# Two-layer block: state-space convolution, quantized projection, LoRA projection, gated expert projection

A Trainium2 kernel in raw Bass, and a series of changes to it. Each change is traced through the code, then its result is given.

The kernel programs five engine queues by hand inside one `nc.Block`, and every dependency between them is a semaphore increment and a wait. Layer 0 runs 16 groups of four heads, in which TensorE convolves with Toeplitz tiles and multiplies one-hot codes by table parts to decode the quantized weights, and then forms the products for four chunks of 512 tokens. Layer 1 stores each chunk of `act` in `x1_store`, multiplies high and low float32r splits of weights and activations, adds a LoRA term and writes the result back into `mid`. The last stage brings `L1_ffn_W` through `w2_rows` into `w_hi` and `w_lo` and computes gate weights for the low-rank experts. It then reloads the residual into `mid`, adds it in `ffn`, transposes the rows and stores them.

## The inputs

The reference program's inputs, by name, type and shape:

~~~text
x: float32 [32, 64, 1024]
itok_B_8_3872: int32 [32]
itok_B_14_62: int32 [32]
L0_cond_log_dt: float32 [64]
L0_cond_C: float32 [64, 64, 2]
L0_cond_log_A_real: float32 [64, 64]
L0_cond_A_imag: float32 [64, 64]
L0_cond_D: float32 [64]
L0_ffn_qweight: int32 [8, 1024, 32]
L0_ffn_lut4: float32 [1024, 16]
L0_ffn_lut8: float32 [1024, 256]
L0_ffn_bias: float32 [1024]
L1_cond_W: float32 [1024, 1024]
L1_cond_b: float32 [1024]
L1_cond_lora_A: float32 [64, 1024, 16]
L1_cond_lora_B: float32 [64, 1024, 16]
L1_ffn_W: float32 [1024, 1024]
L1_ffn_b: float32 [1024]
L1_ffn_A: float32 [1024, 32]
L1_ffn_Bmat: float32 [32, 1024]
L1_ffn_LiMEs: float32 [8, 32]
~~~

## The kernel

This version passes the check below. Parts that the changes do not touch are left out, as marked.

~~~python
from contextlib import ExitStack
import numpy as np
import concourse.bass as bass
from concourse import mybir
F32 = mybir.dt.float32
BF16 = mybir.dt.bfloat16
F32R = mybir.dt.float32r
I32 = mybir.dt.int32
I16 = mybir.dt.int16
U8 = mybir.dt.uint8
ALU = mybir.AluOpType
ACT = mybir.ActivationFunctionType
AX = mybir.AxisListType
P = 128
B, H, L = 32, 64, 1024
T = B * H
KC = L // P
N = 64
NQ = H // 4
TC = 512
NCH = T // TC
R0, R1_, E = 16, 32, 8
BC = TC // H
EST_T = 64.0
LORA_SCALE = 2.0
DELTA_SCALE = 0.5
TWO_PI = 6.283185
MAGIC = 12582912.0
KPAD = P + L
A17 = 17
LW = 3 * A17 + 1
SPLITS = ((0, 3), (3, 6), (6, 8))
NPAIR = 4
# ... lines 34 to 50 left out
def build_kernel(nc, a, out):
    k_pad = nc.dram_tensor("k_pad", (H, KPAD), F32).ap()
    code_lo = nc.dram_tensor("code_lo", (L, L), U8).ap()
    lut_parts = nc.dram_tensor("lut_parts", (L, 16 * LW), BF16).ap()
    x1_store = nc.dram_tensor("x1_store", (NCH, P, KC, TC), F32).ap()
    high_rows = nc.dram_tensor("high_rows", (T,), U8).ap()
    ctx = ExitStack()
    with ctx:
        ctx.enter_context(nc.allow_non_contiguous_dma(reason="biases and the skip weights: a few KB, once"))
        def sb(name, shape, dt):
            return ctx.enter_context(nc.sbuf_tensor(name, shape, dt))
        def sem(name):
            return ctx.enter_context(nc.semaphore(name))
# ... lines 64 to 75 left out
        with ExitStack() as layer0:
            w01 = layer0.enter_context(nc.sbuf_tensor("w01", [P, 2 * KC * L], F32))
            w2 = layer0.enter_context(nc.sbuf_tensor("w2", [P, KC * L], F32))
        hi_lo = sb("hi_lo", [P, 2 * KC * L], F32R)
        w_low = sb("w_low", [P, KC * L], F32R)
        ps = ctx.enter_context(nc.psum_tensor("ps", [P, 8, 512], F32))
        ident = cst[:, C_ID:C_ID + P]
        def cc(at, n=1):
            at = at if at < C_LORA else at - 512
            return cst[:, at:at + n]
# ... lines 86 to 127 left out
        w1t = w2[:, :].rearrange("p (k o) -> p k o", k=KC)
        mid = act[:, :, 0:T]
        w_hi = hi_lo[:, 0:KC * L].rearrange("p (k o) -> p k o", k=KC)
        w_lo = w_low[:, :].rearrange("p (k o) -> p k o", k=KC)
# ... lines 132 to 152 left out
        rows_out = tail.rearrange("p (t two) l -> p t two l", two=2)
        cst_in = sem("cst_in"); ssm_in = sem("ssm_in"); q_loaded = sem("q_loaded"); lut_loaded = sem("lut_loaded")
        len_in = sem("len_in"); d_in = sem("d_in"); bias_in = sem("bias_in")
        held = sem("held")
        dve = sem("dve"); pool = sem("pool")
        act_id = sem("act_id"); act_dup = sem("act_dup"); act_ex = sem("act_ex"); act_big = sem("act_big")
        act_code = sem("act_code"); pool_pow = sem("pool_pow"); pool_parts = sem("pool_parts"); act_shift = sem("act_shift")
        act_lo = sem("act_lo"); code_t_ready = sem("code_t_ready")
        dve_lo = sem("dve_lo"); dve_ssm = sem("dve_ssm"); dve_k = sem("dve_k")
        pe_dup = sem("pe_dup"); pe_code = sem("pe_code"); pe_k = sem("pe_k")
        masks_ready = sem("masks_ready"); p_ready = sem("p_ready"); qc_ready = sem("qc_ready")
        k_stored = sem("k_stored"); lo_stored = sem("lo_stored"); parts_stored = sem("parts_stored")
        xq_in = sem("xq_in"); toe_hi_in = sem("toe_hi_in"); toe_lo_in = sem("toe_lo_in"); conv_hi = sem("conv_hi"); rep_in = [sem("rep_in0"), sem("rep_in1")]; lp_in = sem("lp_in")
        xm_done = sem("xm_done"); lb_done = sem("lb_done"); oh_done = sem("oh_done")
        px_full = sem("px_full"); px_free = sem("px_free"); conv_done = sem("conv_done"); ys_done = sem("ys_done")
        sq_done = sem("sq_done"); unit_done = sem("unit_done");
        mux = [sem("mux%d" % n) for n in range(4)]; mux_free = sem("mux_free"); bits_done = sem("bits_done")
        high_done = sem("high_done"); high_out = sem("high_out"); high_in = sem("high_in"); xr_in = sem("xr_in")
        l0_full = sem("l0_full"); l0_free = sem("l0_free"); l0_sel = sem("l0_sel"); l0_pick = sem("l0_pick"); xt_full = sem("xt_full")
        xres_full = sem("xres_full"); w1_in = sem("w1_in"); w1_full = sem("w1_full"); w1_free = sem("w1_free")
        x1_out = sem("x1_out"); x1_in = sem("x1_in"); x_used = sem("x_used"); w_split = sem("w_split")
        split_hi = sem("split_hi"); split_lo = sem("split_lo"); w_rounded = sem("w_rounded")
        ids_in = sem("ids_in"); aw_in = sem("aw_in"); lmask_in = sem("lmask_in"); la_in = sem("la_in"); lbn_in = sem("lbn_in")
        aw_full = sem("aw_full"); aw_done = sem("aw_done"); bt_full = sem("bt_full"); bt_done = sem("bt_done")
        in_full = sem("in_full"); in_done = sem("in_done"); c_full = sem("c_full"); c_free = sem("c_free")
        zh_full = sem("zh_full"); zh_done = sem("zh_done")
        g_full = sem("g_full"); g_dve = sem("g_dve"); g_act = sem("g_act"); w2_in = [sem("w2_in%d" % n) for n in range(5)]
        w2_full = sem("w2_full"); w2_free = sem("w2_free"); bm_in = sem("bm_in")
        f_full = sem("f_full"); f_free = sem("f_free"); st_used = sem("st_used"); row_free = sem("row_free")
        out_done = sem("out_done")
        block = ctx.enter_context(nc.Block())
        @block.sync
        def _(sp):
            sp.dma_start(cst[:, 0:P], a["cst"][:, 0:P]).then_inc(cst_in, 16)
            sp.dma_start(cst[:, P:C_END - 512], a["cst"][:, 640:C_END]).then_inc(cst_in, 16)
            for b in range(8):
                sp.dma_start(q_in[:, :, b, :], a["L0_ffn_qweight"][b].rearrange("(o p) w -> p o w", p=P)
                             ).then_inc(q_loaded, 16)
            sp.dma_start(ids[:, :], a["itok_B_14_62"].rearrange("(one b) -> one b", one=1)).then_inc(ids_in, 16)
# ... lines 192 to 211 left out
            toe_src = bass.AP(k_pad.tensor, 1, [[4 * KPAD, NQ], [1, P], [KPAD, 4], [1, L]])
            with sp.Fori(0, NQ) as q:
                sp.wait_ge(xm_done, q + 1)
                for hh in range(4):
                    sp.dma_start(xq[32 * hh:32 * hh + 32], x_h[bass.ds(q * 4 + hh, 1)].rearrange("h b l -> (h b) l")
                                 ).then_inc(xq_in, 16)
                sp.wait_ge(lo_stored, 16)
                for half in range(2):
                    sp.wait_ge(oh_done, q * 4 + 2 * half + 2)
                    sp.sem_inc(held, 1)
                    for g in range(4):
                        sp.dma_start(rep[half][:, g // 2, (g % 2) * L:(g % 2 + 1) * L],
                                     lo_rep[bass.ds(q, 1), 4 * half + g]
                                     ).then_inc(rep_in[half], 16)
                sp.wait_ge(parts_stored, 16)
                sp.wait_ge(lb_done, q * 4 + 4)
                sp.sem_inc(held, 1)
                sp.dma_start(lp, lp_src[bass.ds(q, 1)]).then_inc(lp_in, 16)
                sp.wait_ge(k_stored, 80)
                for part, sem_in, used in ((1, toe_hi_in, conv_hi), (0, toe_lo_in, conv_done)):
                    sp.wait_ge(used, q + 1)
                    for hh in range(4):
                        sp.dma_start(toe[:, hh, 512 * part:512 * part + 512],
                                     toe_src[bass.ds(q, 1), :, hh, 512 * part:512 * part + 512]).then_inc(sem_in, 16)
            sp.wait_ge(high_done, 1)
            for hh in range(4):
# ... lines 238 to 243 left out
            x_rows = a["x"].rearrange("b h l -> (b h) l").rearrange("(c t p) l -> c p t l", c=NCH, p=P)
            with sp.Fori(0, NCH) as c:
                sp.wait_ge(xt_full, c * 8 + 8)
                sp.dma_start(xrow, x_rows[bass.ds(c, 1)]).then_inc(xr_in, 16)
                for s in range(2):
                    sp.wait_ge(w1_full, c * 4 + 2 * s + 2)
                    sp.dma_start(w_in, a["L1_cond_W"].rearrange("(n p) i -> n p i", p=P)[bass.ds(c * 2 + s, 1)]
                                 ).then_inc(w1_in, 16)
            sp.wait_ge(w1_full, 4 * NCH + 2)
            sp.wait_ge(ids_in, 16)
            lora_a = a["L1_cond_lora_A"].rearrange("n (k p) r -> n p k r", p=P)
            lora_b = a["L1_cond_lora_B"].rearrange("n (k p) r -> n p k r", p=P)
            with sp.Fori(0, NCH) as c:
                sp.wait_ge(l0_free, c * 8 + 10)
                sp.dma_start(x1_store[bass.ds(c, 1)].rearrange("c p k t -> (c p) k t"),
                             act[:, :, bass.ds(c * TC, TC)]).then_inc(x1_out, 16)
                sp.wait_ge(in_full, c + 1)
                who = []
                for n in range(BC):
                    who.append(sp.value_load(ids[0:1, bass.ds(c * BC + n, 1)], min_val=0, max_val=63))
                    sp.dma_start(la[:, :, R0 * n:R0 * n + R0], lora_a[bass.ds(who[n], 1)]).then_inc(la_in, 16)
                sp.wait_ge(xt_full, 8 * NCH + 8)
                sp.wait_ge(in_done, c + 1)
                sp.sem_inc(held, 1)
                sp.dma_start(lmask, a["cst"][:, C_LORA:C_LORA + TC]).then_inc(lmask_in, 16)
                sp.wait_ge(bt_full, c * 2 + 2)
                for n in range(BC):
                    sp.dma_start(lbn[:, :, R0 * n:R0 * n + R0], lora_b[bass.ds(who[n], 1)]).then_inc(lbn_in, 16)
            for n in range(KC):
                if n == 0:
                    sp.wait_ge(l0_free, 8 * NCH + 2)
                if n == 4:
                    sp.wait_ge(in_full, NCH + 1)
                if n >= 5:
                    sp.wait_ge(w2_full, 2 * n - 8)
                sp.dma_start(w_in2[n % 5], a["L1_ffn_W"][P * n:P * n + P, :].rearrange("p (b l) -> p b l", b=2)
                             ).then_inc(w2_in[n % 5], 16)
                if n == 4:
                    sp.wait_ge(c_full, 8 * NCH)
                    sp.wait_ge(zh_full, NCH)
                    sp.dma_start(bm, a["L1_ffn_Bmat"]).then_inc(bm_in, 16)
            o_rows = out.rearrange("b h l -> (b h) l").rearrange("(c t p) (two l) -> c p t two l", c=NCH, p=P, two=2)
            sp.wait_ge(x1_out, 16 * NCH)
            with sp.Fori(0, NCH) as c:
                sp.wait_ge(split_lo, c * 8 + 8 * NCH + 8)
                sp.dma_start(mid[:, :, bass.ds(c * TC, TC)], x1_store[bass.ds(c, 1)].rearrange("c p k t -> (c p) k t")
                             ).then_inc(x1_in, 16)
                sp.wait_ge(row_free, c * 8 + 12)
                for t in range(4):
                    sp.dma_start(o_rows[bass.ds(c, 1), :, t], rows_out[:, t]).then_inc(out_done, 16)
            sp.wait_ge(out_done, 64 * NCH + 64)
        @block.gpsimd
        def _(pl):
            pl.sem_inc(xm_done, 1)
            pl.sem_inc(lb_done, 4)
            pl.memset(zeros, 0.0).then_inc(pool, 1)
            pl.memset(d_col, 0.0).then_inc(pool, 1)
            pl.memset(small[:, 8:136], 1.0).then_inc(pool, 1)
            pl.memset(small[0:R1_, 3:4], 0.0).then_inc(pool, 1)
            pl.wait_ge(pool, 4)
            for hh in range(4):
                pl.dma_start(d_col[32 * hh:32 * hh + 1, :],
                             a["L0_cond_D"].rearrange("(q hh) -> hh q", hh=4)[hh:hh + 1, :]).then_inc(d_in, 16)
            def over(row, ramp):
                return sm[:, row].unsqueeze(2).broadcast_to([P, H, 32]), ramp.unsqueeze(1).broadcast_to([P, H, 32])
            pl.wait_ge(cst_in, 32)
            pl.wait_ge(dve_ssm, 1)
            pl.tensor_tensor(tp[0], *over(3, cc(C_R32, 32)), ALU.mult).then_inc(pool_pow, 1)
            pl.tensor_tensor(tp[1], *over(3, cc(C_R1, 32)), ALU.mult).then_inc(pool_pow, 1)
            pl.wait_ge(lut_loaded, 32)
            lut_t = lut_in.rearrange("p o a b -> p o b a")
            count = [4]
            def link(*instructions):
                for ins in instructions:
                    ins.then_inc(pool, 1)
                count[0] += len(instructions)
                pl.wait_ge(pool, count[0])
            link(pl.memset(parts[:, :, :, 3 * A17:LW], 0.0))
            for part in range(3):
                high_part, low_part = (parts[:, :, :, A17 * part:A17 * part + 16],
                                       parts[:, :, :, A17 * part + 16:A17 * part + 17])
                link(pl.tensor_copy(high_part, lut_t), pl.tensor_copy(low_part, lut4_in.unsqueeze(3)))
                if part < 2:
                    link(pl.tensor_tensor(lut_t, lut_t, high_part, ALU.subtract),
                         pl.tensor_tensor(lut4_in.unsqueeze(3), lut4_in.unsqueeze(3), low_part, ALU.subtract))
            pl.sem_inc(pool_parts, 1)
            pl.wait_ge(act_big, 5)
            pl.tensor_tensor(tp[4], tp[4], tp[1], ALU.mult).then_inc(qc_ready, 1)
            pl.wait_ge(masks_ready, 1)
            pl.wait_ge(aw_full, 1)
            with pl.Fori(0, NQ) as q:
                pl.wait_ge(xq_in, q * 64 + 64)
                pl.wait_ge(px_full, q * 4 + 2)
                pl.tensor_tensor(xm.rearrange("p (c l) -> p c l", c=KC),
                                 xq.rearrange("p (c l) -> p c l", c=KC)[:, :, ::-1],
                                 mask_rev.rearrange("p (c l) -> p c l", c=KC), ALU.mult).then_inc(xm_done, 1)
                pl.wait_ge(lp_in, q * 16 + 16)
                for pr in range(NPAIR):
                    pl.wait_ge(unit_done, q * 12 + 3 * pr + 3)
                    for g in range(2):
                        ins = pl.tensor_tensor(
                            lb[pr % 2][:, g],
                            lp[:, 2 * pr + g, 0:3 * A17].rearrange("p (s a) -> p s a", s=3).unsqueeze(2)
                            .broadcast_to([P, 3, 8, A17]),
                            cc(C_OWN, 8).unsqueeze(1).unsqueeze(3).broadcast_to([P, 3, 8, A17]), ALU.mult)
                    ins.then_inc(lb_done, 1)
        @block.scalar
        def _(ac):
# ... lines 352 to 410 left out
            def take(q, u):
                pr, j = u // 3, u % 3
                ac.wait_ge(mux[3], q * 12 + u + 2)
                first, end = SPLITS[j]
                src = ps[:, 2 + 2 * j:4 + 2 * j, 0:A17 * 8 * (end - first)].rearrange(
                    "p g (k o a) -> p g k o a", a=A17, o=8)
                for w, row in ((wh, 0), (wl, 16)):
                    ins = ac.activation(
                        w[:, first:end, bass.ds(q * 64 + 16 * pr, 16)].rearrange("p k (g o) -> p g k o", g=2),
                        src[:, :, :, :, row], ACT.Copy)
                ins.then_inc(mux_free, 1)
            def masked_rows(q):
                for k in range(2):
                    ac.wait_ge(px_full, q * 4 + k + 5)
                    ac.activation(ut[:, 4 * k:4 * k + 4], ps[:, k].rearrange("p (c t) -> p c t", c=4), ACT.Copy
                                  ).then_inc(px_free, 1)
            def quad(q, last):
                for u in range(9):
                    take(q, u)
                ac.wait_ge(ys_done, q + 2)
                ac.activation(junk, ys, ACT.Square, accum_out=ssq[:, bass.ds(q, 1)]).then_inc(sq_done, 1)
                take(q, 9)
                for k in range(2):
                    ac.wait_ge(px_full, q * 4 + k + 7)
                    dst = act[:, 4 * k:4 * k + 4, TC:TC + T].rearrange("p c (b h) -> p c b h", b=B)
                    ac.activation(dst[:, :, :, bass.ds(q * 4, 4)],
                                  ps[:, k].rearrange("p (c hh b) -> p c b hh", c=4, hh=4), ACT.Copy
                                  ).then_inc(px_free, 1)
                take(q, 10)
                if not last:
                    masked_rows(q + 1)
                take(q, 11)
# ... lines 443 to 447 left out
            masked_rows(0)
            with ac.Fori(0, NQ - 1) as q:
                quad(q, False)
            quad(NQ - 1, True)
            ac.wait_ge(mux[3], 12 * NQ + 1)
            ac.wait_ge(unit_done, 12 * NQ + 6)
            with ac.Fori(0, NCH) as c:
                for m in range(KC):
                    ac.wait_ge(xt_full, c * 8 + m + 9)
                    ac.wait_ge(l0_free, c * 8 + m + 1)
                    ac.activation(xres[m % 2], ps[:, 4 + m % 2, :], ACT.Copy).then_inc(xres_full, 1)
                    if m in (1, 5):
                        for b in range(2):
                            ac.wait_ge(w1_full, c * 4 + m // 2 + b + 3)
                            ac.activation(w1t[:, 4 * b:4 * b + 4, bass.ds(c * 256 + P * (m // 4), P)],
                                          ps[:, 6 + b].rearrange("p (k o) -> p k o", k=4), ACT.Copy
                                          ).then_inc(w1_free, 1)
            def split(chunk, seq):
                for k in range(KC):
                    ac.wait_ge(x_used, seq * 8 + k + 1)
                    ac.activation(x_hi[:, k], act[:, k, bass.ds(chunk * TC, TC)], ACT.Copy).then_inc(split_hi, 1)
            ac.wait_ge(l0_free, 8 * NCH + 2)
            split(0, 0)
            for m in range(KC):
                ac.activation(w_hi[:, :, P * m:P * m + P], w1t[:, :, P * m:P * m + P], ACT.Copy).then_inc(w_rounded, 1)
            def cond(c, last):
                for b in range(2):
                    ac.wait_ge(bt_full, c * 2 + b + 3)
                    ac.activation(lbt[:, TC * b:TC * b + TC], ps[:, 4 + b, :], ACT.Copy).then_inc(bt_done, 1)
                ac.wait_ge(x1_out, c * 16 + 16)
                for m in range(KC):
                    if m == KC - 1:
                        split(0 if last else c + 1, c + 1)
                    ac.wait_ge(c_full, c * 8 + m + 1)
                    ac.activation(mid[:, m, bass.ds(c * TC, TC)], ps[:, m % 4, :], ACT.Identity,
                                  bias=bias[:, KC + m:KC + m + 1]).then_inc(c_free, 1)
                ac.wait_ge(zh_full, c + 1)
                ac.activation(zh[:, bass.ds(c * TC, TC)], ps[0:R1_ + E, 7, :], ACT.Identity, bias=zbias
                              ).then_inc(zh_done, 1)
            with ac.Fori(0, NCH - 1) as c:
                cond(c, False)
            cond(NCH - 1, True)
            def w2_rows(n):
                for b in range(2):
                    ac.wait_ge(w2_full, 2 * n + b + 1)
                    ac.activation(w_hi[:, 4 * b:4 * b + 4, P * n:P * n + P],
                                  ps[:, 4 + 2 * (n % 2) + b].rearrange("p (k o) -> p k o", k=4), ACT.Copy
                                  ).then_inc(w_rounded, 1)
            for n in range(5):
                w2_rows(n)
            ac.wait_ge(g_dve, 11)
            ac.activation(gs[2], gs[1], ACT.Exp).then_inc(g_act, 1)
            for n in range(5, KC):
                w2_rows(n)
            ac.wait_ge(g_dve, 23)
            ac.activation(gs[4], gs[0], ACT.Exp, scale=-2.0).then_inc(g_act, 1)
            for b in range(2):
                ac.wait_ge(g_full, 4 + b)
                ac.activation(wt[:, TC * b:TC * b + TC], ps[0:E, 6 + b, :], ACT.Copy).then_inc(g_act, 1)
            def ffn(c, last):
                for m in range(KC):
                    if m == 6 and not last:
                        split(c + 1, c + NCH + 1)
                    ac.wait_ge(st_used, c * 8 + m + 3)
                    if m == 0:
                        ac.wait_ge(out_done, c * 64 + 64)
                    ac.activation(rows_out[:, :, m // 4, P * (m % 4):P * (m % 4) + P],
                                  ps[:, 4 + m % 4].rearrange("p (t o) -> p t o", t=4), ACT.Copy).then_inc(row_free, 1)
            with ac.Fori(0, NCH - 1) as c:
                ffn(c, False)
            ffn(NCH - 1, True)
        @block.tensor
        def _(pe):
            pe.sem_inc(conv_done, 1)
            pe.sem_inc(conv_hi, 1)
            pe.sem_inc(px_full, 4)
            pe.sem_inc(x_used, 8)
            pe.sem_inc(in_full, 1)
            pe.sem_inc(bt_full, 2)
# ... lines 527 to 548 left out
            for h in range(H):
                r = 32 * (h % 4)
                mm = pe.matmul(ps[r:r + 32, 1, 32 * (h // 4):32 * (h // 4) + 32], tp[2][:, h], tp[4][:, h],
                               start=(h < 4), stop=True, skip_group_check=True)
            mm.then_inc(pe_k, 1)
            def unit(q, u):
# ... lines 555 to 558 left out
                pe.wait_ge(mux_free, q * 12 + u + 1)
                first, end = SPLITS[j]
                for k in range(first, end):
                    at = A17 * 8 * (k - first)
                    for g in range(2):
                        for part in range(3):
                            mm = pe.matmul(ps[:, 2 + 2 * j + g, at:at + A17 * 8], oh[pr % 2][:, g, k * P:k * P + P],
                                           lb[pr % 2][:, g, part].rearrange("p o a -> p (o a)"), start=(part == 0),
                                           stop=(part == 2), skip_group_check=True)
                mm.then_inc(unit_done, 1)
            def transposes(src, q, batch):
                pe.wait_ge(px_free, q * 4 + batch + 1)
                for c in range(4):
                    k = 4 * (batch % 2) + c
                    mm = pe.transpose(ps[:, batch % 2, c * P:c * P + P], src[:, k * P:k * P + P], ident)
                mm.then_inc(px_full, 1)
            def convolve(bank, j):
                lo = max(512 * bank, P * j)
                for hh in range(4):
                    mm = pe.matmul(ps[32 * hh:32 * hh + 32, bank, lo - 512 * bank:512], ut[:, j, 32 * hh:32 * hh + 32],
                                   toe[:, hh, lo - P * j:512 * bank + 512 - P * j],
                                   start=(j == 0), stop=(j == 4 * bank + 3), skip_group_check=True)
                return mm
# ... lines 582 to 619 left out
                    def products():
                        pe.wait_ge(l0_free, c * 8 + m + 1)
                        for bank, w in ((m % 2, wl), (2 + m % 2, wh)):
                            for k in range(KC):
                                mm = pe.matmul(ps[:, bank, :], w[:, k, P * m:P * m + P],
                                               act[:, k, bass.ds(c * TC + TC, TC)], start=(k == 0), stop=(k == KC - 1))
                        mm.then_inc(l0_full, 1)
                    def x_rows():
                        pe.wait_ge(xres_full, c * 8 + m + 1)
                        for t in range(4):
                            mm = pe.transpose(ps[:, 4 + m % 2, P * t:P * t + P], xrow[:, t, P * m:P * m + P], ident)
                        mm.then_inc(xt_full, 1)
# ... lines 632 to 647 left out
            def product(bank, m, seq, split_wait):
                for k in range(KC):
                    if m == 0:
                        split_wait(seq * 8 + k + 1)
                    for part, (w, x) in enumerate(((w_hi, x_hi), (w_hi, x_lo), (w_lo, x_hi))):
                        mm = pe.matmul(ps[:, bank, :], w[:, k, P * m:P * m + P], x[:, k], start=(k == 0 and part == 0),
                                       stop=False)
                    if m == KC - 1:
                        mm.then_inc(x_used, 1)
            with pe.Fori(0, NCH) as c:
                pe.wait_ge(l0_free, c * 8 + 10)
                pe.wait_ge(la_in, c * 128 + 128)
                pe.wait_ge(in_done, c + 1)
                for k in range(KC):
                    mm = pe.matmul(ps[:, 6, :], la[:, k], act[:, k, bass.ds(c * TC, TC)], start=(k == 0),
                                   stop=(k == KC - 1))
                mm.then_inc(in_full, 1)
# ... lines 665 to 671 left out
                for m in range(KC):
                    pe.wait_ge(c_free, c * 8 + m + 1)
                    pe.wait_ge(w_split, m + 1)
                    product(m % 4, m, c, lambda n: pe.wait_ge(split_lo, n))
                    if m == 0:
                        pe.wait_ge(bt_done, c * 2 + 4)
                        pe.wait_ge(in_done, c + 2)
                    pe.matmul(ps[:, m % 4, :], lbt[:, P * m:P * m + P], inter, start=False, stop=True
                              ).then_inc(c_full, 1)
                pe.wait_ge(zh_done, c + 1)
                for k in range(KC):
                    pe.wait_ge(c_free, c * 8 + k + 5)
                    pe.sem_inc(held, 1)
                    mm = pe.matmul(ps[0:R1_ + E, 7, :], aw[:, k, :], mid[:, k, bass.ds(c * TC, TC)], start=(k == 0),
                                   stop=(k == KC - 1))
                mm.then_inc(zh_full, 1)
            def w2_rows(n):
                pe.wait_ge(w2_in[n % 5], 16 * (n // 5) + 16)
                for b in range(2):
                    if n >= 2:
                        pe.wait_ge(w2_free, 2 * n + b - 3)
                    for k in range(4):
                        mm = pe.transpose(ps[:, 4 + 2 * (n % 2) + b, P * k:P * k + P],
                                          w_in2[n % 5][:, b, P * k:P * k + P], ident)
                    mm.then_inc(w2_full, 1)
            w2_rows(0)
            pe.wait_ge(zh_done, NCH + 1)
            anchors = zh.rearrange("r (n two) -> r n two", two=2)[:, :, 1]
            for g in range(8):
                pe.matmul(ps[:, 0, E * g:E * g + E], anchors[0:R1_, P * g:P * g + P], lim_sb[:, R1_:R1_ + E],
                          start=True, stop=True, skip_group_check=True)
            for g in range(8):
                mm = pe.matmul(ps[:, 3, E * g:E * g + E], anchors[R1_:R1_ + E, P * g:P * g + P],
                               cst[R1_:R1_ + E, R1_:R1_ + E], start=True, stop=True, skip_group_check=True)
            mm.then_inc(g_full, 1)
            w2_rows(1)
            pe.wait_ge(g_dve, 2)
            pe.transpose(ps[0:2, 1, 0:P], g1[0][:, 0:2], ident).then_inc(g_full, 1)
            w2_rows(2)
            pe.wait_ge(g_dve, 5)
            pe.matmul(ps[:, 2, 0:2], ones[0:2, :], g1[2][0:2, 0:2], start=True, stop=True).then_inc(g_full, 1)
            for n in range(3, KC):
                w2_rows(n)
            def weights(c, m):
                pe.wait_ge(f_free, c * 8 + m + 1)
                product(m % 4, m, c + NCH, lambda n: pe.wait_ge(split_lo, n))
            def experts(c, m):
                pe.matmul(ps[:, m % 4, :], bm[:, P * m:P * m + P], zp[:, bass.ds(c * TC, TC)], start=False,
                          stop=True).then_inc(f_full, 1)
            def rows(c, m):
                pe.wait_ge(f_free, c * 8 + m + 5)
                pe.wait_ge(row_free, c * 8 + m + 1)
                for t in range(4):
                    mm = pe.transpose(ps[:, 4 + m % 4, P * t:P * t + P], stage[m % 2][:, P * t:P * t + P], ident)
                mm.then_inc(st_used, 1)
            pe.sem_inc(st_used, 2)
            pe.wait_ge(w2_free, 16)
            pe.wait_ge(g_dve, 6)
            weights(0, 0)
            pe.wait_ge(g_dve, 30)
            for g in range(8):
                mm = pe.transpose(ps[0:E, 6 + g // 4, P * (g % 4):P * (g % 4) + P], gs[5][:, g], ident)
                if g % 4 == 3:
                    mm.then_inc(g_full, 1)
            weights(0, 1)
            pe.wait_ge(g_act, 4)
            for b in range(2):
                mm = pe.matmul(ps[0:R1_, 4 + b, :], lim_sb[0:E, 0:R1_], wt[:, TC * b:TC * b + TC], start=True, stop=True)
            mm.then_inc(g_full, 1)
            weights(0, 2)
            pe.wait_ge(bm_in, 16)
            pe.wait_ge(g_dve, 32)
            for m in range(3):
                experts(0, m)
            for m in range(3, KC):
                weights(0, m)
                if m == 3:
                    rows(0, 0)
                    rows(0, 1)
                else:
                    rows(0, m - 2)
                experts(0, m)
            rows(0, KC - 2)
            with pe.Fori(1, NCH) as c:
                for m in range(KC):
                    weights(c, m)
                    experts(c, m)
                    if m:
                        rows(c, m - 1)
                    else:
                        rows(c - 1, KC - 1)
            rows(NCH - 1, KC - 1)
        @block.vector
        def _(ve):
            count = [0]
            def link(ins):
                count[0] += 1
                ins.then_inc(dve, 1)
                ve.wait_ge(dve, count[0])
            ve.sem_inc(oh_done, 4)
            ve.sem_inc(f_free, 4)
            ve.sem_inc(ys_done, 1)
            ve.sem_inc(mux[3], 1)
# ... lines 775 to 782 left out
            def over(row, ramp):
                return sm[:, row].unsqueeze(2).broadcast_to([P, H, 32]), ramp.unsqueeze(1).broadcast_to([P, H, 32])
# ... lines 785 to 910 left out
            with ve.Fori(0, NCH) as c:
                ve.wait_ge(l0_free, c * 8 + 2)
                ve.tensor_copy(high_now, high_all[:, bass.ds(c * TC, TC)]).then_inc(l0_pick, 1)
                for m in range(KC):
                    if m == 0:
# ... lines 916 to 924 left out
            def split(chunk, seq):
                for k in range(KC):
                    ve.wait_ge(split_hi, seq * 8 + k + 1)
                    ve.tensor_tensor(x_lo[:, k], act[:, k, bass.ds(chunk * TC, TC)], x_hi[:, k].bitcast(F32),
                                     ALU.subtract).then_inc(split_lo, 1)
            def projections(c):
                ve.wait_ge(in_full, c + 2)
                ve.wait_ge(lmask_in, c * 16 + 16)
                ve.tensor_tensor(inter, ps[:, 6, :], lmask, ALU.mult).then_inc(in_done, 1)
            split(0, 0)
            for m in range(KC):
                ve.wait_ge(w_rounded, m + 1)
                block_m = w1t[:, :, P * m:P * m + P]
                ve.tensor_tensor(w_lo[:, :, P * m:P * m + P], block_m, w_hi[:, :, P * m:P * m + P].bitcast(F32),
                                 ALU.subtract).then_inc(w_split, 1)
                if m == 1:
                    projections(0)
            split(1, 1)
            with ve.Fori(1, NCH - 1) as c:
                projections(c)
                split(c + 1, c + 1)
            projections(NCH - 1)
            split(0, NCH)
            def w2_rows(n):
                for b in range(2):
                    ve.wait_ge(w_rounded, KC + 2 * n + b + 1)
                    at = (slice(None), slice(4 * b, 4 * b + 4), slice(P * n, P * n + P))
                    ve.tensor_tensor(w_lo[at], ps[:, 4 + 2 * (n % 2) + b].rearrange("p (k o) -> p k o", k=4),
                                     w_hi[at].bitcast(F32), ALU.subtract).then_inc(w2_free, 1)
            def step(ins):
                gate[0] += 1
                ins.then_inc(g_dve, 1)
                ve.wait_ge(g_dve, gate[0])
            gate = [0]
            wide = lambda x: x.unsqueeze(2).broadcast_to([P, 8, E])
            w2_rows(0)
            ve.wait_ge(g_full, 1)
            step(ve.tensor_copy(gt.rearrange("p s g e -> p s (g e)"), ps[:, 0:4:3, 0:64]))
            step(ve.tensor_reduce(g1[0][:, 0:2], gt, AX.XY, ALU.max, apply_absolute_value=True))
            w2_rows(1)
            ve.wait_ge(g_full, 2)
            step(ve.tensor_reduce(g1[1][0:2, 0:1], ps[0:2, 1, 0:P], AX.X, ALU.max))
            step(ve.tensor_scalar(g1[1][0:2, 1:2], g1[1][0:2, 0:1], 1e-6, None, ALU.max))
            step(ve.tensor_scalar(g1[2][0:2, 0:2], cst[0:2, 0:2], g1[1][0:2, 1:2], None, ALU.mult))
            w2_rows(2)
            ve.wait_ge(g_full, 3)
            step(ve.reciprocal(g1[3][:, 0:2], ps[:, 2, 0:2]))
            step(ve.tensor_scalar(g1[3][:, 2:4], g1[3][:, 0:2], 0.5, None, ALU.mult))
            step(ve.tensor_scalar(gs[0], gt[:, 0], g1[3][:, 2:3], None, ALU.mult))
            step(ve.scalar_tensor_tensor(gs[0], gt[:, 1], g1[3][:, 3:4], gs[0], ALU.mult, ALU.add))
            step(ve.tensor_reduce(g1[4], gs[0], AX.X, ALU.max))
            step(ve.tensor_tensor(gs[1], gs[0], wide(g1[4]), ALU.subtract))
            w2_rows(3)
            w2_rows(4)
            ve.wait_ge(g_act, 1)
            step(ve.tensor_reduce(g1[5], gs[2], AX.X, ALU.add))
            step(ve.reciprocal(g1[6], g1[5]))
            step(ve.tensor_tensor(gs[1], gs[2], wide(g1[6]), ALU.mult))
            for g in range(8):
                step(ve.max(gs[3][:, g], gs[1][:, g]))
            step(ve.tensor_tensor(gs[0], gs[1], wide(gs[3][:, :, 1]), ALU.subtract))
            for n in range(5, KC):
                w2_rows(n)
            ve.wait_ge(g_act, 2)
            step(ve.tensor_scalar(gs[4], gs[4], 1.0, None, ALU.add))
            step(ve.reciprocal(gs[4], gs[4]))
            step(ve.tensor_tensor(gs[2], gs[1], gs[4], ALU.mult))
            step(ve.tensor_reduce(g1[7], gs[2], AX.X, ALU.add))
            step(ve.tensor_scalar(g1[8], g1[7], 1e-9, None, ALU.add))
            step(ve.reciprocal(g1[9], g1[8]))
            step(ve.tensor_tensor(gs[5], gs[2], wide(g1[9]), ALU.mult))
            ve.wait_ge(g_full, 6)
            for b in range(2):
                step(ve.scalar_tensor_tensor(
                    zp[:, 2 * TC * b:2 * TC * b + 2 * TC].rearrange("r (n two) -> r n two", two=2),
                    zh[0:R1_, 2 * TC * b:2 * TC * b + 2 * TC].rearrange("r (n two) -> r n two", two=2), DELTA_SCALE,
                    ps[0:R1_, 4 + b, :].unsqueeze(2).broadcast_to([R1_, TC, 2]), ALU.mult, ALU.mult))
            def ffn(c, last):
                ve.wait_ge(x1_in, c * 16 + 16)
                for m in range(KC):
                    ve.wait_ge(f_full, c * 8 + m + 1)
                    ve.wait_ge(st_used, c * 8 + m + 1)
                    ve.scalar_tensor_tensor(stage[m % 2], ps[:, m % 4, :], bias[:, 2 * KC + m:2 * KC + m + 1],
                                            mid[:, m, bass.ds(c * TC, TC)], ALU.add, ALU.add).then_inc(f_free, 1)
                    if m == 6 and not last:
                        split(c + 1, c + NCH + 1)
            with ve.Fori(0, NCH - 1) as c:
                ffn(c, False)
            ffn(NCH - 1, True)
_INPUTS = ["x", "itok_B_8_3872", "itok_B_14_62", "L0_cond_log_dt", "L0_cond_C", "L0_cond_log_A_real", "L0_cond_A_imag",
           "L0_cond_D", "L0_ffn_qweight", "L0_ffn_lut4", "L0_ffn_lut8", "L0_ffn_bias", "L1_cond_W", "L1_cond_b",
           "L1_cond_lora_A", "L1_cond_lora_B", "L1_ffn_W", "L1_ffn_b", "L1_ffn_A", "L1_ffn_Bmat", "L1_ffn_LiMEs"]
def kernel(**inputs):
    import concourse.bacc as bacc
    from concourse.bass_utils import run_bass_kernel_spmd
    nc = bacc.Bacc("TRN2", target_bir_lowering=False, num_devices=1)
    arrays = {name: np.ascontiguousarray(inputs[name]) for name in _INPUTS}
    arrays["cst"], arrays["feature_rows"] = shape_constants()
    aps = {name: nc.dram_tensor("in_" + name, x.shape, mybir.dt.from_np(x.dtype), kind="ExternalInput").ap()
           for name, x in arrays.items()}
    out = nc.dram_tensor("out_rows", (B, H, L), F32, kind="ExternalOutput").ap()
    build_kernel(nc, aps, out)
    result = run_bass_kernel_spmd(nc, [{"in_" + name: x for name, x in arrays.items()}], core_ids=[0])
    return result.results[0]["out_rows"]
~~~

## The check

Each version is built for the chip and then run in the instruction-level simulator with its race detector on. The run must end, and the outputs must be finite and agree with the reference within bounds. A version can fail by a data race (a PSUM bank conflict among them), a semaphore race, a deadlock, NaN or inf, wrong values, a read of memory that it has not written, or a refusal by the build. The simulator fills memory that was never written with NaN and refuses most reads of bytes that still belong to an earlier tile.

## Change 1, to the kernel above

~~~diff
--- before.py
+++ after.py
@@ -170,7 +170,7 @@
         high_done = sem("high_done"); high_out = sem("high_out"); high_in = sem("high_in"); xr_in = sem("xr_in")
         l0_full = sem("l0_full"); l0_free = sem("l0_free"); l0_sel = sem("l0_sel"); l0_pick = sem("l0_pick"); xt_full = sem("xt_full")
         xres_full = sem("xres_full"); w1_in = sem("w1_in"); w1_full = sem("w1_full"); w1_free = sem("w1_free")
-        x1_out = sem("x1_out"); x1_in = sem("x1_in"); x_used = sem("x_used"); w_split = sem("w_split")
+        x1_out = sem("x1_out"); x1_in = [sem("x1_in%d" % k) for k in range(KC)]; x_used = sem("x_used"); w_split = sem("w_split")
         split_hi = sem("split_hi"); split_lo = sem("split_lo"); w_rounded = sem("w_rounded")
         ids_in = sem("ids_in"); aw_in = sem("aw_in"); lmask_in = sem("lmask_in"); la_in = sem("la_in"); lbn_in = sem("lbn_in")
         aw_full = sem("aw_full"); aw_done = sem("aw_done"); bt_full = sem("bt_full"); bt_done = sem("bt_done")
@@ -283,14 +283,25 @@
                     sp.wait_ge(zh_full, NCH)
                     sp.dma_start(bm, a["L1_ffn_Bmat"]).then_inc(bm_in, 16)
             o_rows = out.rearrange("b h l -> (b h) l").rearrange("(c t p) (two l) -> c p t two l", c=NCH, p=P, two=2)
-            sp.wait_ge(x1_out, 16 * NCH)
-            with sp.Fori(0, NCH) as c:
-                sp.wait_ge(split_lo, c * 8 + 8 * NCH + 8)
-                sp.dma_start(mid[:, :, bass.ds(c * TC, TC)], x1_store[bass.ds(c, 1)].rearrange("c p k t -> (c p) k t")
-                             ).then_inc(x1_in, 16)
+            def residual(c, first):
+                for k in range(KC):
+                    sp.wait_ge(split_lo, c * 8 + 8 * NCH + k + 1)
+                    sp.sem_inc(held, 1)
+                    if not first:
+                        sp.wait_ge(f_free, c * 8 + k - 3)
+                        sp.sem_inc(held, 1)
+                    sp.dma_start(mid[:, k, bass.ds(c * TC, TC)],
+                                 x1_store[bass.ds(c, 1), :, k].rearrange("c p t -> (c p) t")).then_inc(x1_in[k], 16)
+            def results(c):
                 sp.wait_ge(row_free, c * 8 + 12)
                 for t in range(4):
                     sp.dma_start(o_rows[bass.ds(c, 1), :, t], rows_out[:, t]).then_inc(out_done, 16)
+            sp.wait_ge(x1_out, 16 * NCH)
+            residual(0, True)
+            with sp.Fori(0, NCH - 1) as c:
+                residual(c + 1, False)
+                results(c)
+            results(NCH - 1)
             sp.wait_ge(out_done, 64 * NCH + 64)
         @block.gpsimd
         def _(pl):
@@ -497,13 +508,14 @@
                 w2_rows(n)
             ac.wait_ge(g_dve, 11)
             ac.activation(gs[2], gs[1], ACT.Exp).then_inc(g_act, 1)
-            for n in range(5, KC):
-                w2_rows(n)
+            w2_rows(5)
             ac.wait_ge(g_dve, 23)
             ac.activation(gs[4], gs[0], ACT.Exp, scale=-2.0).then_inc(g_act, 1)
             for b in range(2):
                 ac.wait_ge(g_full, 4 + b)
                 ac.activation(wt[:, TC * b:TC * b + TC], ps[0:E, 6 + b, :], ACT.Copy).then_inc(g_act, 1)
+            w2_rows(6)
+            w2_rows(7)
             def ffn(c, last):
                 for m in range(KC):
                     if m == 6 and not last:
@@ -710,7 +722,7 @@
             w2_rows(2)
             pe.wait_ge(g_dve, 5)
             pe.matmul(ps[:, 2, 0:2], ones[0:2, :], g1[2][0:2, 0:2], start=True, stop=True).then_inc(g_full, 1)
-            for n in range(3, KC):
+            for n in range(3, 6):
                 w2_rows(n)
             def weights(c, m):
                 pe.wait_ge(f_free, c * 8 + m + 1)
@@ -725,19 +737,23 @@
                     mm = pe.transpose(ps[:, 4 + m % 4, P * t:P * t + P], stage[m % 2][:, P * t:P * t + P], ident)
                 mm.then_inc(st_used, 1)
             pe.sem_inc(st_used, 2)
-            pe.wait_ge(w2_free, 16)
             pe.wait_ge(g_dve, 6)
+            pe.wait_ge(w2_free, 2)
             weights(0, 0)
+            pe.wait_ge(w2_free, 12)
             pe.wait_ge(g_dve, 30)
             for g in range(8):
                 mm = pe.transpose(ps[0:E, 6 + g // 4, P * (g % 4):P * (g % 4) + P], gs[5][:, g], ident)
                 if g % 4 == 3:
                     mm.then_inc(g_full, 1)
+            w2_rows(6)
             weights(0, 1)
+            pe.wait_ge(w2_free, 14)
             pe.wait_ge(g_act, 4)
             for b in range(2):
                 mm = pe.matmul(ps[0:R1_, 4 + b, :], lim_sb[0:E, 0:R1_], wt[:, TC * b:TC * b + TC], start=True, stop=True)
             mm.then_inc(g_full, 1)
+            w2_rows(7)
             weights(0, 2)
             pe.wait_ge(bm_in, 16)
             pe.wait_ge(g_dve, 32)
@@ -983,8 +999,7 @@
             for g in range(8):
                 step(ve.max(gs[3][:, g], gs[1][:, g]))
             step(ve.tensor_tensor(gs[0], gs[1], wide(gs[3][:, :, 1]), ALU.subtract))
-            for n in range(5, KC):
-                w2_rows(n)
+            w2_rows(5)
             ve.wait_ge(g_act, 2)
             step(ve.tensor_scalar(gs[4], gs[4], 1.0, None, ALU.add))
             step(ve.reciprocal(gs[4], gs[4]))
@@ -993,17 +1008,19 @@
             step(ve.tensor_scalar(g1[8], g1[7], 1e-9, None, ALU.add))
             step(ve.reciprocal(g1[9], g1[8]))
             step(ve.tensor_tensor(gs[5], gs[2], wide(g1[9]), ALU.mult))
+            w2_rows(6)
             ve.wait_ge(g_full, 6)
             for b in range(2):
                 step(ve.scalar_tensor_tensor(
                     zp[:, 2 * TC * b:2 * TC * b + 2 * TC].rearrange("r (n two) -> r n two", two=2),
                     zh[0:R1_, 2 * TC * b:2 * TC * b + 2 * TC].rearrange("r (n two) -> r n two", two=2), DELTA_SCALE,
                     ps[0:R1_, 4 + b, :].unsqueeze(2).broadcast_to([R1_, TC, 2]), ALU.mult, ALU.mult))
+            w2_rows(7)
             def ffn(c, last):
-                ve.wait_ge(x1_in, c * 16 + 16)
                 for m in range(KC):
                     ve.wait_ge(f_full, c * 8 + m + 1)
                     ve.wait_ge(st_used, c * 8 + m + 1)
+                    ve.wait_ge(x1_in[m], c * 16 + 16)
                     ve.scalar_tensor_tensor(stage[m % 2], ps[:, m % 4, :], bias[:, 2 * KC + m:2 * KC + m + 1],
                                             mid[:, m, bass.ds(c * TC, TC)], ALU.add, ALU.add).then_inc(f_free, 1)
                     if m == 6 and not last:
~~~

The residual load into `mid` becomes one DMA per `k`, each on its own `x1_in[k]` and issued a chunk ahead, and `w2_rows(6)` and `w2_rows(7)` move in among the gate steps. Two things are to be checked: whether `weights(0, 7)` reads `w_hi` and `w_lo` only after `w2_rows(7)` has filled them, and whether each `x1_in[k]` has at most one DMA in flight.

`weights(0, 7)` reads columns 896 to 1023 of `w_hi` and `w_lo`. `ac` fills those of `w_hi` in `w2_rows(7)`; `ve` waits for `w_rounded` at 23 and 24, fills those of `w_lo`, and only then enters `ffn`. `f_free` begins at 4 through `ve.sem_inc(f_free, 4)`, and `weights(0, 7)` waits for 8, so four `ffn` instructions have completed. The Trainium skill's PSUM page calls VectorE's queue strict FIFO, so `w2_rows(7)` ran before all four. `pe` issued its own `w2_rows(7)` ahead of `weights(0, 2)`, into banks 6 and 7 that `g_act` at 4 had released, so the fill never needs the waiting product.

For chunk `c` after the first, block `k` waits for `f_free` at `c * 8 + k - 3`. That is 4 + 8(c - 1) + (k + 1), the count after `ffn` has finished `m == k` of chunk `c - 1`. Before that instruction `ve` waited for `x1_in[k]` at 16c, the full count of every earlier DMA on it. One DMA per semaphore is in flight.

Verdict: it passes the check.

Result: the version passed the check.

## Change 2, to the kernel above

~~~diff
--- before.py
+++ after.py
@@ -283,14 +283,22 @@
                     sp.wait_ge(zh_full, NCH)
                     sp.dma_start(bm, a["L1_ffn_Bmat"]).then_inc(bm_in, 16)
             o_rows = out.rearrange("b h l -> (b h) l").rearrange("(c t p) (two l) -> c p t two l", c=NCH, p=P, two=2)
-            sp.wait_ge(x1_out, 16 * NCH)
-            with sp.Fori(0, NCH) as c:
-                sp.wait_ge(split_lo, c * 8 + 8 * NCH + 8)
-                sp.dma_start(mid[:, :, bass.ds(c * TC, TC)], x1_store[bass.ds(c, 1)].rearrange("c p k t -> (c p) k t")
-                             ).then_inc(x1_in, 16)
+            def residual(c):
+                for k in range(KC):
+                    sp.wait_ge(split_lo, c * 8 + 8 * NCH + k + 1)
+                    sp.sem_inc(held, 1)
+                    sp.dma_start(mid[:, k, bass.ds(c * TC, TC)],
+                                 x1_store[bass.ds(c, 1), :, k].rearrange("c p t -> (c p) t")).then_inc(x1_in, 16)
+            def results(c):
                 sp.wait_ge(row_free, c * 8 + 12)
                 for t in range(4):
                     sp.dma_start(o_rows[bass.ds(c, 1), :, t], rows_out[:, t]).then_inc(out_done, 16)
+            sp.wait_ge(x1_out, 16 * NCH)
+            residual(0)
+            with sp.Fori(0, NCH - 1) as c:
+                residual(c + 1)
+                results(c)
+            results(NCH - 1)
             sp.wait_ge(out_done, 64 * NCH + 64)
         @block.gpsimd
         def _(pl):
@@ -1000,10 +1008,10 @@
                     zh[0:R1_, 2 * TC * b:2 * TC * b + 2 * TC].rearrange("r (n two) -> r n two", two=2), DELTA_SCALE,
                     ps[0:R1_, 4 + b, :].unsqueeze(2).broadcast_to([R1_, TC, 2]), ALU.mult, ALU.mult))
             def ffn(c, last):
-                ve.wait_ge(x1_in, c * 16 + 16)
                 for m in range(KC):
                     ve.wait_ge(f_full, c * 8 + m + 1)
                     ve.wait_ge(st_used, c * 8 + m + 1)
+                    ve.wait_ge(x1_in, c * 128 + 16 * m + 16)
                     ve.scalar_tensor_tensor(stage[m % 2], ps[:, m % 4, :], bias[:, 2 * KC + m:2 * KC + m + 1],
                                             mid[:, m, bass.ds(c * TC, TC)], ALU.add, ALU.add).then_inc(f_free, 1)
                     if m == 6 and not last:
~~~

The residual load into `mid` becomes eight DMAs per chunk, one per `k`, all on `x1_in` and issued a chunk ahead, and `ffn` waits on `x1_in` before each `m`. Two things are to be checked: whether `x1_in` at `c * 128 + 16 * m + 16` means that block `m` has landed, and whether each `residual` DMA overwrites `mid` only after its last reader.

`residual(0)` issues eight DMAs, each adding 16 to the one `x1_in`. Between them `sp` waits only for `split_lo` at 33 to 40, which `split(0, NCH)` on `ve` raises well before `ffn`, so all eight can be in flight together. Each block spans 128 partitions and is spread over 16 DMA engines. The Trainium skill's DMA page says each engine posts its own count, and that DMAs in flight on one semaphore can fill each other's wait. Eight engines that have finished blocks 0 and 1 already make 16. At `c` = 0 and `m` = 0 the wait for 16 can then pass with half of block 0 missing.

The last reader of old block `k` in chunk `c` is `split` with `seq` equal to `c + NCH`: `ac` copies it, then `ve` subtracts and brings `split_lo` to `c * 8 + 8 * NCH + k + 1`, exactly the DMA's threshold. The `zh` products ended before `sp.wait_ge(zh_full, NCH)`. The overwrite is ordered, but the arrival is not: `scalar_tensor_tensor` can add stale `mid`.

Verdict: it fails with a semaphore race.

Result: the version failed with a semaphore race.

~~~text
SemaphoreRace: DVE (I-5358) waits for semaphore $168 x1_in >= 16, which can be met by SP (I-471) (incremented it to 16) and also by SP (I-492) (incremented it to 128): on hardware the wait may pass after either.
~~~

## Change 3, on top of change 1

~~~diff
--- before.py
+++ after.py
@@ -283,13 +283,10 @@
                     sp.wait_ge(zh_full, NCH)
                     sp.dma_start(bm, a["L1_ffn_Bmat"]).then_inc(bm_in, 16)
             o_rows = out.rearrange("b h l -> (b h) l").rearrange("(c t p) (two l) -> c p t two l", c=NCH, p=P, two=2)
-            def residual(c, first):
+            def residual(c):
                 for k in range(KC):
                     sp.wait_ge(split_lo, c * 8 + 8 * NCH + k + 1)
                     sp.sem_inc(held, 1)
-                    if not first:
-                        sp.wait_ge(f_free, c * 8 + k - 3)
-                        sp.sem_inc(held, 1)
                     sp.dma_start(mid[:, k, bass.ds(c * TC, TC)],
                                  x1_store[bass.ds(c, 1), :, k].rearrange("c p t -> (c p) t")).then_inc(x1_in[k], 16)
             def results(c):
@@ -297,9 +294,9 @@
                 for t in range(4):
                     sp.dma_start(o_rows[bass.ds(c, 1), :, t], rows_out[:, t]).then_inc(out_done, 16)
             sp.wait_ge(x1_out, 16 * NCH)
-            residual(0, True)
+            residual(0)
             with sp.Fori(0, NCH - 1) as c:
-                residual(c + 1, False)
+                residual(c + 1)
                 results(c)
             results(NCH - 1)
             sp.wait_ge(out_done, 64 * NCH + 64)
@@ -759,6 +756,7 @@
             pe.wait_ge(g_dve, 32)
             for m in range(3):
                 experts(0, m)
+            pe.wait_ge(w2_free, 16)
             for m in range(3, KC):
                 weights(0, m)
                 if m == 3:
~~~

The `f_free` wait in front of each residual DMA is removed, and `pe` gains a wait for `w2_free` at 16 before `weights(0, 3)`. Two things are to be checked: whether each `x1_in[k]` increment is waited for before the next DMA on that semaphore is issued, and whether `w2_free` can reach 16 from work that does not depend on `pe` passing that wait.

Chunk 1's DMA for block `k` now waits only for `split_lo` at 41 + k. `ve` raises those counts in `split(1, 5)`, called inside `ffn` for chunk 0 once the `m == 6` instruction has been issued. The waits on `x1_in[0]` to `x1_in[6]` at 16 stand before that call, so they precede the second increments. The wait on `x1_in[7]` at 16 stands after it, in the `m == 7` trip. `split_lo` at 48 lets `sp` issue the second DMA on `x1_in[7]` while that wait is still ahead, and `sp` never waited for the first DMA to land. Two DMAs can be in flight on this semaphore, and counts from both can make 16.

`w2_free` reaches 16 in `w2_rows(7)` on `ve`, which needs `w_rounded` at 24, hence `w2_full` at 16 from `pe`'s own `w2_rows(7)`. `pe` issues that before `weights(0, 2)`, and the `g_full` counts that `ac` and `ve` need come earlier too, so the new wait is satisfiable. The fault is block 7: `ffn` can read it in chunk 0 before it has fully landed.

Verdict: it fails with a semaphore race.

Result: the version failed with a semaphore race.

~~~text
SemaphoreRace: SP (I-621) increments semaphore 175:x1_in7 from 16 to 32 and is not ordered after DVE (I-5363)'s wait for it >= 16, which can be met by SP (I-492) (incremented it to 16) and also by this update: on hardware the wait may pass after either.
~~~
